# A change to a kernel

A Trainium2 kernel in Tile for eight cores. Each change is traced through the code before it is run; then its result is given, and at the end why.

## The inputs

From the reference program:

~~~python
kernel_name = 'mk_flamingo_gated_d1_seqx_r4_957b65'
~~~

The reference program's inputs, by name, type and shape, before any split over the cores:

~~~text
x: bfloat16 [4, 512, 512]
ctx_2048: bfloat16 [4, 1601, 512]
g_xattn: bfloat16 [1]
g_ffn: bfloat16 [1]
L0_xattn_q_w: bfloat16 [512, 512]
L0_xattn_q_b: bfloat16 [512]
L0_xattn_k_w: bfloat16 [512, 512]
L0_xattn_k_b: bfloat16 [512]
L0_xattn_v_w: bfloat16 [512, 512]
L0_xattn_v_b: bfloat16 [512]
L0_xattn_k_img_w: bfloat16 [512, 512]
L0_xattn_k_img_b: bfloat16 [512]
L0_xattn_v_img_w: bfloat16 [512, 512]
L0_xattn_v_img_b: bfloat16 [512]
L0_xattn_o_w: bfloat16 [512, 512]
L0_xattn_o_b: bfloat16 [512]
L0_xattn_norm_q_w: bfloat16 [512]
L0_xattn_norm_k_w: bfloat16 [512]
L0_xattn_norm_k_img_w: bfloat16 [512]
L0_ffn_w_gate: bfloat16 [512, 8]
L0_ffn_w_gate_up: bfloat16 [8, 512, 512]
L0_ffn_w_down: bfloat16 [8, 256, 512]
L0_ffn_w_sh_gate_up: bfloat16 [512, 2048]
L0_ffn_w_sh_down: bfloat16 [1024, 512]
~~~

## The kernel

This version passes the check below. Lines that stand in the diff are not repeated here, as marked.

~~~python
import concourse.bass as bass
import concourse.tile as tile
from concourse import mybir
from concourse.libnrt import PhysicalAddress, get_dma_mask_from_physical
from concourse.masks import make_identity
from contextlib import ExitStack
F32 = mybir.dt.float32
BF = mybir.dt.bfloat16
AF = mybir.ActivationFunctionType
OP = mybir.AluOpType
H = 512
NH = 16
HD = 32
IMG = 257
TXTH = 672
QC = 128
NC = 2
E = 8
LIM = 76.0
NBO = 7
def input_shard_spec():
    return {
        "x": (("core_a", "core_b"), "hbm", None),
        "ctx_2048": (("core_a", "core_b"), None, None),
    }
def kernel(tc, ins, outs):
    nc = tc.nc
    out = outs[0]
    with ExitStack() as st:
# ... lines 30 to 53 stand in the diff
        ctx = ins["ctx_2048"][0]
        cn_ = pc.tile([128, 8, H], BF, name="cn", tag="big0")
        cn = cn_[:, 0:NBO, :]
        ident = pc.tile([128, 128], BF, name="ident")
        make_identity(nc, ident[:])
        nc.vector.memset(cn[:, NBO - 1, :], 0.0)
        wnat = {}
        def load_w(name, eng):
            nat = pc.tile([128, 4, 512], BF, name="wnat", tag=f"wgu{7 - len(wnat)}")
            eng.dma_start(out=nat[:], in_=ins[name][:, :].rearrange("(o p) c -> p o c", p=128))
            wnat[name] = nat
        names = ["L0_xattn_norm_k_w", "L0_xattn_k_b", "L0_xattn_norm_q_w", "L0_xattn_norm_k_img_w",
                 "L0_xattn_k_img_b", "L0_xattn_v_b", "L0_xattn_v_img_b"]
        NKW, KB, NQW, NKIW, KIB, VB, VIB = range(7)
        vrow = pc.tile([8, H], BF, name="vrow")
        gt = pc.tile([128, 2], BF, name="gt")
        qb_bc = pc.tile([128, H], BF, name="qb_bc")
        ob_bc = pc.tile([128, H], BF, name="ob_bc")
        xs = pc.tile([128, NC, H], BF, name="xs")
        for i, n in enumerate(names):
            nc.scalar.dma_start(out=vrow[i:i + 1, :], in_=ins[n][:].unsqueeze(0))
        nc.scalar.dma_start(out=qb_bc[:], in_=ins["L0_xattn_q_b"][:].partition_broadcast(128))
        nc.scalar.dma_start(out=xs[:], in_=ins["x"][0].rearrange("(t p) c -> p t c", p=128))
        load_w("L0_xattn_k_w", nc.sync)
        nc.sync.dma_start(out=cn[:, 1:6, :], in_=ctx[bass.ds(par * TXTH + IMG, 640), :].rearrange("(b p) c -> p b c", p=128))
        nc.sync.dma_start(out=cn[0:32, 6, :], in_=ctx[bass.ds(par * TXTH + IMG + 640, 32), :])
        load_w("L0_xattn_q_w", nc.sync)
        nc.sync.dma_start(out=cn[64:65, 6, :], in_=ctx[256:257, :])
        nc.sync.dma_start(out=cn[:, 0, :], in_=ctx[bass.ds(par * 128, 128), :])
        load_w("L0_xattn_v_w", nc.sync)
        load_w("L0_xattn_k_img_w", nc.sync)
        load_w("L0_xattn_v_img_w", nc.sync)
        load_w("L0_xattn_o_w", nc.sync)
        nc.gpsimd.dma_start(out=gt[:, 0:1], in_=ins["g_xattn"][:].partition_broadcast(128))
        nc.gpsimd.dma_start(out=gt[:, 1:2], in_=ins["g_ffn"][:].partition_broadcast(128))
# ... lines 89 to 97 stand in the diff
            for j in range(4):
                nc.gpsimd.memset(hs[j * 32:(j + 1) * 32, oc, oc * 4 + j:oc * 4 + j + 1], 1.0)
        V = pc.tile([128, NBO + 1, NH, 33], BF, name="V")
        nc.gpsimd.memset(V[:, 0:6, :, 32:33], 1.0)
        nc.gpsimd.memset(V[:, 6:8, :, :], 0.0)
        nc.gpsimd.memset(V[0:64, 6, :, 32:33], 1.0)
        nc.gpsimd.memset(V[64:65, 7, :, 32:33], 1.0)
        iota = pc.tile([128, E], F32, name="iota")
        nc.gpsimd.iota(iota[:], [[1, E]], base=0, channel_multiplier=0, allow_small_or_imprecise_dtypes=True)
        kk = pc.tile([128, 8, NH], F32, name="kk")
        nc.vector.memset(kk[:, 6:8, :], 0.0)
        sq_ = pc.tile([128, 4, 896], BF, name="sq", tag="big2")
        sq = sq_[:, :, 0:840]
        nc.vector.memset(sq[:, :, 800:840], 0.0)
        ssk = pc.tile([128, 8], F32, name="ssk")
        nc.vector.memset(ssk[:], 1.0)
        nlk = pc.tile([128, 1], F32, name="nlk")
        nc.vector.memset(nlk[:], 0.0)
        nlq = pc.tile([128, 1], F32, name="nlq")
        nc.vector.memset(nlq[:], 0.0)
        tg = pc.tile([128, NC], F32, name="tg")
        nc.scalar.activation(tg[:], gt[:], AF.Tanh)
        cnt = [0]
        def evict(out_, in_):
            cnt[0] += 1
            if cnt[0] % 2 == 0:
                nc.vector.tensor_copy(out_, in_)
            else:
                nc.scalar.copy(out_, in_)
# ... lines 127 to 140 stand in the diff
        def layernorm(dst, src):
            stats = small.tile([128, 6], F32, name="stats", tag="stats")
            nc.vector.bn_stats(stats[:], src)
            mv = small.tile([128, 2], F32, name="mv", tag="mv")
            nc.vector.bn_aggr(mv[:], stats[:])
            ve = small.tile([128, 1], F32, name="ve", tag="ve")
            nc.vector.tensor_scalar_add(ve[:], mv[:, 1:2], 1e-5)
            rs = small.tile([128, 1], F32, name="rs", tag="rs")
            rsqrt(rs[:], ve[:])
# ... lines 150 to 159 stand in the diff
        qsm = pc.tile([128, 4], F32, name="qsm")
        vbs = pc.tile([128, 4], F32, name="vbs")
        cT = pc.tile([128, 4, 1024], BF, name="cT", tag="big1")
        qss = pc.tile([128, NC, NH], F32, name="qss")
        def ctx_t(b):
            rows = 65 if b == 6 else 128
            t = tp_tile()
            for cc in range(4):
                nc.tensor.transpose(t[:, cc * 128:cc * 128 + rows], cn[0:rows, b, cc * 128:(cc + 1) * 128], ident[0:rows, 0:rows])
            evict(cT[:, :, b * 128:b * 128 + rows], t[:, 0:512].rearrange("p (c k) -> p c k", c=4)[:, :, 0:rows])
        def vectors():
            t = tp_tile()
            for oc in range(4):
# ... lines 173 to 189 stand in the diff
                for cc in range(4):
                    nc.tensor.matmul(kp[:, oc:oc + 1], w[:, cc, oc * 128:(oc + 1) * 128], cT[:, cc, 832:833],
# ... lines 192 to 199 stand in the diff
            for i, b in enumerate(blks):
                c0, rows = {6: (768, 32), 7: (768, 65)}.get(b, (b * 128, 128))
                for oc in range(4):
                    nc.tensor.matmul(ssp[0:rows, i * 16:(i + 1) * 16], sq[:, oc, c0:c0 + rows], hs[:, oc, :],
                                     start=first, stop=i == len(blks) - 1 and oc == 3, skip_group_check=True)
                    first = False
            parts, c0 = [], blks[0]
            n = len(blks) - 1
            parts.append((slice(0, 128), slice(c0, c0 + n), ssp[:, 0:n * 16].rearrange("p (b h) -> p b h", h=NH)))
            lr = slice(0, 32) if blks[-1] == 6 else slice(64, 65)
# ... lines 210 to 220 stand in the diff
            if i == 0:
                nc.vector.reduce_max(nrm[:, 0, :], kk[:].rearrange("p b h -> p h b"), axis=mybir.AxisListType.X)
            t = tp_tile()
            nc.tensor.transpose(t[0:NH, 0:128], nrm[:, i, :], ident[:])
            nc.vector.reduce_max(dst[0:NH, :], t[0:NH, 0:128], axis=mybir.AxisListType.X)
        def x_t(c):
            xn = small.tile([128, H], BF, name="xn", tag="xn")
            layernorm(xn[:], xs[:, c, :])
            t = tp_tile()
            for cc in range(4):
                nc.tensor.transpose(t[:, cc * 128:(cc + 1) * 128], xn[:, cc * 128:(cc + 1) * 128], ident[:])
            xnT = small.tile([128, 4, QC], BF, name="xnT", tag="aT")
            evict(xnT[:], t[:, 0:512].rearrange("p (c k) -> p c k", c=4))
            return xnT
# ... lines 235 to 243 stand in the diff
            nc.vector.tensor_scalar_add(ss[:], ss[:], 512e-6)
            rq = small.tile([128, 1], F32, name="rq", tag="rq")
            rsqrt(rq[:], ss[:])
            qn = small.tile([128, H], BF, name="qn", tag="attn")
            nc.vector.tensor_scalar_mul(qn[:], qf[:], rq[:])
            return qn
        def q_t(c, qn):
# ... lines 251 to 265 stand in the diff
            for oc in range(4):
                nc.tensor.matmul(qs_ps[:, 0:NH], sqq[:, oc, :], hs[:, oc, :], start=oc == 0, stop=oc == 3)
            nc.vector.tensor_copy(qss[:, c, :], qs_ps[:, 0:NH])
        def vproj(b, w):
            vp = pp_tile()
            n = 32 if b == 6 else 128
            for cc in range(4):
                nc.tensor.matmul(vp[0:n, :], cT[:, cc, b * 128:b * 128 + n], w[:, cc, :], start=cc == 0, stop=cc == 3)
            evict(V[0:n, b, :, 0:32], vp[0:n, :].rearrange("p (h d) -> p h d", h=NH))
        def vlone(w):
            vp = pp_tile()
# ... lines 277 to 291 stand in the diff
                self.acc, self.fresh, self.queue = {}, {}, []
            def unit(self, kind, g):
                bank, slot = self.banks(kind, g)
                if bank not in self.acc:
# ... lines 296 to 318 stand in the diff
        att0 = Attention(0, lambda kind, g: divmod(kind * 4 + g, 3), 3)
        with tc.manual_schedule(engines={mybir.EngineType.PE}):
            wkT = transpose_w("L0_xattn_k_w")
# ... lines 322 to 361 stand in the diff
                lambda: qsums(0, qT[0]),
                lambda: qsums(1, qT[1]),
# ... lines 364 to 383 stand in the diff
                pa_ = PhysicalAddress.from_phys(me ^ 1)
# ... lines 385 to 399 stand in the diff
        wg = pc.tile([128, 4, E], BF, name="wg")
        nc.sync.dma_start(out=wg[:], in_=ins["L0_ffn_w_gate"][:, :].rearrange("(c p) e -> p c e", p=128))
        nc.sync.dma_start(out=wsg[:], in_=ins["L0_ffn_w_sh_gate_up"][:, :].rearrange("(c p) f -> p c f", p=128))
        nc.sync.dma_start(out=wsd[:], in_=ins["L0_ffn_w_sh_down"][:, :].rearrange("(c p) f -> p c f", p=128))
        wgu = []
        for e in range(E):
            w = pc.tile([128, 4, 512], BF, name=f"wgu{e}", tag=f"wgu{e}")
            nc.sync.dma_start(out=w[:], in_=ins["L0_ffn_w_gate_up"][e].rearrange("(c p) f -> p c f", p=128))
            nc.sync.dma_start(out=wdn[:, e], in_=ins["L0_ffn_w_down"][e].rearrange("(c p) f -> p c f", p=128))
            wgu.append(w)
        def head_t(attn, aT, g):
            t = tb()
            nc.tensor.transpose(t[:, 0:128], attn[:, g * 128:(g + 1) * 128], ident[:])
# ... lines 413 to 424 stand in the diff
                nc.vector.reciprocal(rc[:, 0:n], att0.acc[i][:, 0:n, :, 32:33])
                nc.vector.tensor_tensor(tmp[:, i * 3:i * 3 + n], att0.acc[i][:, 0:n, :, 0:32], rc[:, 0:n].broadcast_to([128, n, 4, HD]), OP.mult)
            attn = small.tile([128, H], BF, name="attn", tag="attn")
            nc.vector.tensor_add(attn[:].rearrange("p (g h d) -> p g h d", g=4, h=4), tmp[:, 0:4], tmp[:, 4:8])
            aT = small.tile([128, 4, QC], BF, name="aT", tag="aT")
            for g in range(4):
                head_t(attn, aT, g)
            return aT
        def attention1():
            attn = small.tile([128, H], BF, name="attn", tag="attn")
# ... lines 435 to 442 stand in the diff
                head_t(attn, aT, g)
            return aT
        def attention_safe(c):
            aT = small.tile([128, 4, QC], BF, name="aT", tag="aT")
            attn = small.tile([128, H], BF, name="attn", tag="attn")
# ... lines 448 to 459 stand in the diff
                    t = tb()
                    for j in range(4):
                        nc.tensor.transpose(t[:, j * 128:(j + 1) * 128], mr[:, j * 128:(j + 1) * 128], ident[:])
                    mq = small.tile([128, 4], F32, name="mq", tag="ls")
                    nc.vector.reduce_max(mq[:], t[:, 0:512].rearrange("p (j k) -> p j k", j=4), axis=mybir.AxisListType.X)
                    mb = small.tile([128, 4], BF, name="mb", tag="comb")
                    nc.vector.tensor_copy(mb[:], mq[:])
                    bc = sp()
                    for j in range(4):
                        nc.tensor.matmul(bc[:, j * 128:(j + 1) * 128], mb[:, j:j + 1].broadcast_to([128, 128]), ident[:], start=True, stop=True)
# ... lines 470 to 487 stand in the diff
                head_t(attn, aT, g)
            return aT
# ... lines 490 to 496 stand in the diff
            o = sp()
            for cc in range(4):
                nc.tensor.matmul(o[:], aT[:, cc, :], woT[:, cc, :], start=cc == 0, stop=cc == 3)
            xb = small.tile([128, H], F32, name="xb", tag="xb")
            nc.vector.scalar_tensor_tensor(xb[:], ob_bc[:], tg[:, 0:1], xs[:, c], OP.mult, OP.add)
            x1 = small.tile([128, H], F32, name="x1", tag="x1")
            nc.vector.scalar_tensor_tensor(x1[:], o[:], tg[:, 0:1], xb[:], OP.mult, OP.add)
            hn = small.tile([128, H], BF, name="hn", tag="xn")
            layernorm(hn[:], x1[:])
            t = tb()
            for cc in range(4):
                nc.tensor.transpose(t[:, cc * 128:(cc + 1) * 128], hn[:, cc * 128:(cc + 1) * 128], ident[:])
            hT = small.tile([128, 4, QC], BF, name="hT", tag="hT")
            nc.vector.tensor_copy(hT[:], t[:, 0:512].rearrange("p (c k) -> p c k", c=4))
            lg = sp()
            for cc in range(4):
                nc.tensor.matmul(lg[:, 0:E], hT[:, cc, :], wg[:, cc, :], start=cc == 0, stop=cc == 3)
            ls = small.tile([128, E], F32, name="ls", tag="ls")
            nc.vector.tensor_copy(ls[:], lg[:, 0:E])
            mx = small.tile([128, E], F32, name="mx", tag="mx")
            mi = small.tile([128, E], mybir.dt.uint32, name="mi", tag="mi")
            nc.vector.max_with_indices(mx[:], mi[:], ls[:])
            mf = small.tile([128, 2], F32, name="mf", tag="mf")
            nc.vector.tensor_copy(mf[:], mi[:, 0:2])
            d = small.tile([128, 1], F32, name="d", tag="d")
            nc.vector.tensor_sub(d[:], mx[:, 0:1], mx[:, 1:2])
            w12 = small.tile([128, 2], F32, name="w12", tag="w12")
            nc.scalar.activation(w12[:, 0:1], d[:], AF.Tanh, scale=0.5)
            nc.vector.tensor_scalar(w12[:, 1:2], w12[:, 0:1], -0.25, 0.25, OP.mult, OP.add)
            nc.vector.tensor_scalar(w12[:, 0:1], w12[:, 0:1], 0.25, 0.25, OP.mult, OP.add)
            cb = small.tile([128, 2, E], F32, name="cb", tag="cb")
            for i in range(2):
                nc.vector.tensor_scalar(cb[:, i], iota[:], mf[:, i:i + 1], w12[:, i:i + 1], OP.is_equal, OP.mult)
            comb = small.tile([128, E], BF, name="comb", tag="comb")
            nc.vector.tensor_add(comb[:], cb[:, 0], cb[:, 1])
            wb = small.tile([128, E, QC], BF, name="wb", tag="wb")
            for half in range(2):
                wp = sp()
                for e in range(4):
                    nc.tensor.matmul(wp[:, e * 128:(e + 1) * 128], comb[:, half * 4 + e:half * 4 + e + 1].broadcast_to([128, 128]), ident[:],
                                     start=True, stop=True)
                nc.vector.tensor_copy(wb[:, half * 4:half * 4 + 4, :], wp[:].rearrange("p (e k) -> p e k", e=4))
            return x1, hT, wb
        units = [("s", i) for i in range(4)] + [("e", e) for e in range(E)]
# ... lines 541 to 547 stand in the diff
                            lhsT = wgu[i][:, cc, fc * 128:(fc + 1) * 128]
                        else:
                            f0 = (fc // 2) * 1024 + (i * 2 + fc % 2) * 128
                            lhsT = wsg[:, cc, f0:f0 + 128]
                        nc.tensor.matmul(gu[:, fc * QC:(fc + 1) * QC], lhsT, hT[:, cc, :], start=cc == 0, stop=cc == 3, skip_group_check=True)
                th = fpool.tile([128, 2 * QC], F32, name="th", tag="th")
                nc.scalar.activation(th[:], gu[:, 0:2 * QC], AF.Tanh, scale=0.5)
                sg = fpool.tile([128, 2 * QC], F32, name="sg", tag="sg")
                nc.vector.scalar_tensor_tensor(sg[:], th[:], 1.0, gu[:, 0:2 * QC], OP.add, OP.mult)
                act = fpool.tile([128, 2, QC], BF, name="act", tag="act")
                if kd == "e":
                    a0 = fpool.tile([128, 2, QC], BF, name="a0", tag="a0")
                    nc.vector.tensor_mul(a0[:].rearrange("p f q -> p (f q)"), gu[:, 2 * QC:], sg[:])
                    nc.vector.tensor_tensor(act[:], a0[:], wb[:, i:i + 1, :].broadcast_to([128, 2, QC]), OP.mult)
                else:
                    nc.vector.scalar_tensor_tensor(act[:].rearrange("p f q -> p (f q)"), sg[:], 0.5, gu[:, 2 * QC:], OP.mult, OP.mult)
                for fc in range(2):
                    wd = wdn[:, i, fc, :] if kd == "e" else wsd[:, i * 2 + fc, :]
                    nc.tensor.matmul(facc[:], act[:, fc, :], wd, start=ui == 0 and fc == 0, stop=ui == len(units) - 1 and fc == 1)
                yield
            mine = small.tile([128, H], BF, name="mine", tag="mine")
            nc.vector.scalar_tensor_tensor(mine[:], facc[:], tg[:, 1:2], x1[:], OP.mult, OP.add)
            return mine
        ov = out[:, :, :].rearrange("b s h -> (b s) h").rearrange("(r t p) h -> p r t h", r=8, p=128)
        def gather(c, mine, extra=False):
            every = pc.tile([128, 8, H], BF, name=f"every{c}", tag=f"big{c}")
            with tc.collective(replica_groups=groups, shared_outs=[every[:]] + ([nallq[:]] if extra else []), sems=2 if extra else 1) as cc_:
                if extra:
                    cc_.remote_dma_broadcast_einops(nallq[:], nlq[:], remote_sem=cc_.sems[1], repeat="R p f -> S p R f")
                cc_.remote_dma_broadcast_einops(every[:], mine[:], remote_sem=cc_.sems[0], repeat="R p f -> S p R f")
                if extra:
                    cc_.wait_inc(cc_.sems[1], 16, acquire=[nallq[:]])
                cc_.wait_inc(cc_.sems[0], 16, acquire=[every[:]])
            nc.sync.dma_start(out=ov[:, :, c], in_=every[:])
        def run(gen):
            try:
                while True:
                    next(gen)
            except StopIteration as stop:
                return stop.value
        a0 = attention0_rest()
        second = attention1()
        ch0 = chain(0, a0)
        first = ffn(0, *ch0)
        step = 0
        while True:
            try:
                next(second)
            except StopIteration as stop:
# ... lines 597 to 603 stand in the diff
        bnd = pc.tile([128, 2], F32, name="bnd")
        nc.vector.reduce_max(bnd[:, 0:1], nallk[:, :, 0], axis=mybir.AxisListType.X)
        nc.vector.reduce_max(bnd[:, 1:2], nallq[:, :, 0], axis=mybir.AxisListType.X)
        bprod = pc.tile([128, 1], BF, name="bprod")
        nc.vector.tensor_mul(bprod[:], bnd[:, 0:1], bnd[:, 1:2])
        t = tb()
        nc.tensor.transpose(t[0:1, 0:128], bprod[:], ident[:])
        bmax = pc.tile([1, 1], F32, name="bmax")
        nc.vector.reduce_max(bmax[:], t[0:1, 0:128], axis=mybir.AxisListType.X)
        flag = pc.tile([1, 1], mybir.dt.int32, name="flag")
        nc.vector.tensor_scalar(flag[:], bmax[:], LIM * LIM, None, OP.is_gt)
        m1 = run(ffn(1, *ch1))
        gather(1, m1)
        unsafe = nc.values_load(flag[0:1, 0:1], min_val=0, max_val=1)
        with tc.If(unsafe != 0):
            for c in range(NC):
                a = attention_safe(c)
                gather(c, run(ffn(c, *chain(c, a))))
~~~

## The check

Each version is built for the chip and then run in the instruction-level simulator with its race detector on. The run must end, and the outputs must be finite and agree with the reference within bounds. A version can fail by a data race, a semaphore race, a deadlock, NaN or inf, wrong values, a read of memory that it has not written, or a refusal by the build. The simulator fills memory that was never written with NaN and refuses most reads of bytes that still belong to an earlier tile. Tile gives a tile its slot at its first write; tiles of one tag take their slots in the order in which the code first writes them, while other ready work may be reordered; a deadlock over slots is found when the kernel is built. The race detector takes semaphore waits and drains, with what follows from them, as order. Queue order serves between TensorE's matmuls and transposes, except in the row-tile case below; on another engine it does not order a compute instruction's write after an earlier compute instruction's read, whatever the distance. It also counts as data races, when nothing orders them, two engines on one PSUM bank and 32-partition quadrant, reads included; two matmuls from different row tiles of one tiling mode into one bank and quadrant; and two Pool instructions in which different Q7 cores both read or both write the same 16 partitions, the cores being counted from each operand's start partition. A wait on an engine's compute instruction covers its earlier compute instructions. Most reads of SBUF or PSUM bytes last written under another tensor's name are refused, padding included.

## Change 1, to the kernel above

~~~diff
--- before.py
+++ after.py
@@ -30,24 +30,33 @@
         pc = st.enter_context(tc.tile_pool(name="const", bufs=1))
         wtp = st.enter_context(tc.tile_pool(name="wtp", bufs=3))
         small = st.enter_context(tc.tile_pool(name="small", bufs=2))
-        ppool = st.enter_context(tc.tile_pool(name="pp", bufs=6))
+        ppool = st.enter_context(tc.tile_pool(name="pp", bufs=4))
         fpool = st.enter_context(tc.tile_pool(name="ff", bufs=2))
-        ps = st.enter_context(tc.tile_pool(name="ps", bufs=4, space=bass.MemoryType.PSUM))
+        ps = st.enter_context(tc.tile_pool(name="ps", bufs=2, space=bass.MemoryType.PSUM))
         pa = st.enter_context(tc.tile_pool(name="pa", bufs=1, space=bass.MemoryType.PSUM))
+        half = []
+        def s_half():
+            if not half:
+                t = ps.tile([128, 2, 512], F32, name="s", tag="s")
+                half.extend([t[:, 1], t[:, 0]])
+            return half.pop()
+        cctr = [0]
         def sp():
-            return ps.tile([128, 512], F32, name="s", tag="s")
+            cctr[0] += 1
+            return pa.tile([128, 512], F32, name="gu", tag=f"acc{1 + cctr[0] % 2}")
         def tb():
-            return ps.tile([128, 1024], BF, name="tb", tag="s")
+            cctr[0] += 1
+            return pa.tile([128, 1024], BF, name="tb", tag=f"acc{1 + cctr[0] % 2}")
         tctr = [0]
-        slots = [(ps, "s"), (pa, "acc0"), (ps, "s"), (pa, "acc1"), (ps, "s"), (pa, "acc2"), (ps, "s"), (pa, "facc")]
+        slots = ["s", "acc0", "s", "acc1", "s", "acc2", "s", "facc"]
+        def pp_tile():
+            tag = slots[tctr[0] % len(slots)]
+            tctr[0] += 1
+            if tag == "s":
+                return s_half()
+            return pa.tile([128, 512], F32, name="pp", tag=tag)[:]
         def tp_tile():
-            pool, tag = slots[tctr[0] % len(slots)]
-            tctr[0] += 1
-            return pool.tile([128, 1024], BF, name="tb", tag=tag)
-        def pp_tile():
-            pool, tag = slots[tctr[0] % len(slots)]
-            tctr[0] += 1
-            return pool.tile([128, 512], F32, name="pp", tag=tag)
+            return pp_tile().bitcast(BF)
         pid = nc.sync.partition_id()
         par = pid % 2
         groups = [list(range(8))]
@@ -89,9 +98,10 @@
         nc.gpsimd.dma_start(out=ob_bc[:], in_=ins["L0_xattn_o_b"][:].partition_broadcast(128))
         negh = pc.tile([128, 16], F32, name="negh")
         nc.vector.memset(negh[:], -0.5)
-        qbd = [pc.tile([128, 4, 4 * QC], BF, name=f"qbd{c}") for c in range(NC)]
-        for c in range(NC):
-            nc.gpsimd.memset(qbd[c][:], 0.0)
+        qbt = [pc.tile([128, 4, 4 * QC], BF, name=f"qbt{c}") for c in range(NC)]
+        qbi = [pc.tile([128, 4, 4 * QC], BF, name=f"qbi{c}") for c in range(NC)]
+        for t_ in qbt + qbi:
+            nc.gpsimd.memset(t_[:], 0.0)
         hs = pc.tile([128, 4, NH], BF, name="hs")
         nc.gpsimd.memset(hs[:], 0.0)
         for oc in range(4):
@@ -127,14 +137,14 @@
         def transpose_w(name):
             nat = wnat[name]
             wT = wtp.tile([128, 4, H], BF, name="wT", tag="wT")
-            for half in range(2):
+            for hf in range(2):
                 t = tp_tile()
-                tv = t[:].rearrange("p (c o k) -> p c o k", c=2, o=4)
+                tv = t.rearrange("p (c o k) -> p c o k", c=2, o=4)
                 for cc in range(2):
                     for oc in range(4):
-                        c0 = (half * 2 + cc) * 128
+                        c0 = (hf * 2 + cc) * 128
                         nc.tensor.transpose(tv[:, cc, oc], nat[:, oc, c0:c0 + 128], ident[:])
-                evict(wT[:, half * 2:half * 2 + 2, :], t[:].rearrange("p (c o) -> p c o", c=2))
+                evict(wT[:, hf * 2:hf * 2 + 2, :], t.rearrange("p (c o) -> p c o", c=2))
             return wT
         def rsqrt(out_, in_, p0=0):
             nc.gpsimd.tensor_tensor(out_, in_, negh[p0:p0 + in_.shape[0], 0:in_.shape[-1]], op=OP.pow)
@@ -150,10 +160,15 @@
             nc.vector.tensor_scalar(dst, src, mv[:, 0:1], rs[:], OP.subtract, OP.mult)
         kT = pc.tile([128, 4, 800], BF, name="kT")
         nc.vector.memset(kk[:, 0:6, :], 0.0)
-        kM = pc.tile([128, 4, 66], BF, name="kM")
-        rk = pc.tile([128, 8], F32, name="rk")
-        rkp = pc.tile([128, 8], F32, name="rkp")
+        kMt = pc.tile([128, 4, 66], BF, name="kMt")
+        kMi = pc.tile([128, 4, 66], BF, name="kMi")
+        nc.gpsimd.memset(kMt[:], 0.0)
+        nc.gpsimd.memset(kMi[:], 0.0)
+        ones = pc.tile([128, 128], BF, name="ones")
+        nc.gpsimd.memset(ones[:], 1.0)
         rk2 = pc.tile([128, 8], F32, name="rk2")
+        qst = pc.tile([128, 4], F32, name="qst")
+        qsi = pc.tile([128, 4], F32, name="qsi")
         nrm = pc.tile([128, 2, NH], BF, name="nrm")
         vcol = pc.tile([128, 4, 8], F32, name="vcol")
         qsc = pc.tile([128, 4], F32, name="qsc")
@@ -173,17 +188,29 @@
                 nc.tensor.transpose(t[:, oc * 8:oc * 8 + 7], vrow[0:7, oc * 128:(oc + 1) * 128], ident[0:7, 0:7])
             nc.vector.tensor_copy(vcol[:, :, 0:7], t[:, 0:32].rearrange("p (o v) -> p o v", v=8)[:, :, 0:7])
             nc.vector.tensor_scalar_mul(qsc[:], vcol[:, :, NQW], float(512.0 / (32.0 ** 0.5)))
+            nc.vector.tensor_mul(qst[:], qsc[:], vcol[:, :, NKW])
+            nc.vector.tensor_mul(qsi[:], qsc[:], vcol[:, :, NKIW])
             nc.vector.tensor_max(qsm[:], vcol[:, :, NKW], vcol[:, :, NKIW])
             nc.vector.scalar_tensor_tensor(qsm[:], vcol[:, :, NKW], -1.0, qsm[:], OP.mult, OP.max)
             nc.vector.scalar_tensor_tensor(qsm[:], vcol[:, :, NKIW], -1.0, qsm[:], OP.mult, OP.max)
+            nc.vector.tensor_mul(qsm[:], qsm[:], qsc[:])
             nc.vector.tensor_add(vbs[:], vcol[:, :, VB], vcol[:, :, VIB])
-        def kproj(w, bi, wi, oc, c0, n):
-            kp = pp_tile()
-            for cc in range(4):
-                nc.tensor.matmul(kp[:, 0:n], w[:, cc, oc * 128:(oc + 1) * 128], cT[:, cc, c0:c0 + n], start=cc == 0, stop=cc == 3)
-            bias = vcol[:, oc, bi:bi + 1]
-            nc.scalar.activation(sq[:, oc, c0:c0 + n], kp[:, 0:n], AF.Square, bias=bias)
-            nc.vector.tensor_scalar(kT[:, oc, c0:c0 + n], kp[:, 0:n], bias, vcol[:, oc, wi:wi + 1], OP.add, OP.mult)
+        def key_scale(c0, n):
+            ss = pp_tile()
+            for oc in range(4):
+                nc.tensor.matmul(ss[:, 0:n], ones[:], sq[:, oc, c0:c0 + n], start=oc == 0, stop=oc == 3)
+            se = small.tile([128, 336], F32, name="se", tag="se")
+            nc.vector.tensor_scalar_add(se[:, 0:n], ss[:, 0:n], 512e-6)
+            rkb = small.tile([128, 336], F32, name="rkb", tag="rkb")
+            nc.gpsimd.tensor_tensor(rkb[:, 0:n], se[:, 0:n], negh[:, 0:1].broadcast_to([128, n]), op=OP.pow)
+            return rkb
+        def kproj(w, bi, oc, c0, n, kp):
+            for cc in range(4):
+                nc.tensor.matmul(kp, w[:, cc, oc * 128:(oc + 1) * 128], cT[:, cc, c0:c0 + n], start=cc == 0, stop=cc == 3, skip_group_check=True)
+            nc.scalar.activation(sq[:, oc, c0:c0 + n], kp, AF.Square, bias=vcol[:, oc, bi:bi + 1])
+        def kstore(bi, kps, rkb, c0, n):
+            for oc in range(4):
+                nc.vector.scalar_tensor_tensor(kT[:, oc, c0:c0 + n], kps[oc], vcol[:, oc, bi:bi + 1], rkb[:, 0:n], OP.add, OP.mult)
         def klone(w):
             kp = pp_tile()
             for oc in range(4):
@@ -192,8 +219,11 @@
                                      start=cc == 0, stop=cc == 3, skip_group_check=True)
             kb = small.tile([128, 4], F32, name="kb", tag="mq")
             nc.vector.tensor_add(kb[:], kp[:, 0:4], vcol[:, :, KIB])
-            nc.vector.tensor_mul(kM[:, :, 64], kb[:], vcol[:, :, NKIW])
             nc.vector.tensor_mul(sq[:, :, 832], kb[:], kb[:])
+            return kb
+        def klone_store(kb):
+            rkb = key_scale(832, 1)
+            nc.vector.tensor_scalar_mul(kMi[:, :, 64], kb[:], rkb[:, 0:1])
         def ksums(blks):
             ssp = pp_tile()
             first = True
@@ -210,11 +240,8 @@
             parts.append((lr, slice(blks[-1], blks[-1] + 1), ssp[lr, n * 16:(n + 1) * 16].rearrange("p (b h) -> p b h", h=NH)))
             for r, cs, src in parts:
                 nc.vector.reduce_sum(ssk[r, cs], src, axis=mybir.AxisListType.X)
-            for r, cs, src in parts:
                 nc.vector.tensor_scalar_add(ssk[r, cs], ssk[r, cs], 512e-6)
-                rsqrt(rk[r, cs], ssk[r, cs], r.start)
-            for r, cs, src in parts:
-                nc.vector.tensor_mul(rk2[r, cs], rk[r, cs], rk[r, cs])
+                nc.vector.reciprocal(rk2[r, cs], ssk[r, cs])
                 w = cs.stop - cs.start
                 nc.vector.tensor_tensor(kk[r, cs, :], src, rk2[r, cs].unsqueeze(2).broadcast_to([r.stop - r.start, w, NH]), OP.mult)
         def norm_max(i, dst):
@@ -235,9 +262,9 @@
         def qproj(c, xnT, wqT):
             q_ps = pp_tile()
             for cc in range(4):
-                nc.tensor.matmul(q_ps[:], xnT[:, cc, :], wqT[:, cc, :], start=cc == 0, stop=cc == 3)
+                nc.tensor.matmul(q_ps, xnT[:, cc, :], wqT[:, cc, :], start=cc == 0, stop=cc == 3)
             qf = small.tile([128, H], F32, name="qf", tag="xb")
-            nc.vector.tensor_add(qf[:], q_ps[:], qb_bc[:])
+            nc.vector.tensor_add(qf[:], q_ps, qb_bc[:])
             ss = small.tile([128, 1], F32, name="ss", tag="ss")
             junk = small.tile([128, H], BF, name="junk", tag="xn")
             nc.scalar.activation(junk[:], qf[:], AF.Square, accum_out=ss[:])
@@ -251,15 +278,17 @@
             t = tp_tile()
             for oc in range(4):
                 nc.tensor.transpose(t[:, oc * 128:(oc + 1) * 128], qn[:, oc * 128:(oc + 1) * 128], ident[:])
-            qT = small.tile([128, 4, QC], BF, name="qT", tag="hT")
-            nc.vector.tensor_tensor(qT[:], t[:, 0:512].rearrange("p (o k) -> p o k", o=4), qsc[:].unsqueeze(2).broadcast_to([128, 4, QC]), OP.mult)
-            for j in range(4):
-                sl = slice(j * 32, (j + 1) * 32)
-                nc.vector.tensor_copy(qbd[c][sl, :, j * QC:(j + 1) * QC], qT[sl])
-            return qT
-        def qsums(c, qT):
-            qw = small.tile([128, 4, QC], F32, name="qw", tag="x1")
-            nc.vector.tensor_tensor(qw[:], qT[:], qsm[:].unsqueeze(2).broadcast_to([128, 4, QC]), OP.mult)
+            tv = t[:, 0:512].rearrange("p (o k) -> p o k", o=4)
+            for qb, w, eng in ((qbt, qst, nc.vector), (qbi, qsi, nc.gpsimd)):
+                qT = small.tile([128, 4, QC], BF, name="qT", tag="hT")
+                nc.vector.tensor_tensor(qT[:], tv, w[:].unsqueeze(2).broadcast_to([128, 4, QC]), OP.mult)
+                for j in range(4):
+                    sl = slice(j * 32, (j + 1) * 32)
+                    eng.tensor_copy(qb[c][sl, :, j * QC:(j + 1) * QC], qT[sl])
+            qw = small.tile([128, 4, QC], BF, name="qw", tag="qw")
+            nc.vector.tensor_tensor(qw[:], tv, qsm[:].unsqueeze(2).broadcast_to([128, 4, QC]), OP.mult)
+            return qw
+        def qsums(c, qw):
             sqq = small.tile([128, 4, QC], BF, name="sqq", tag="wb")
             nc.scalar.activation(sqq[:], qw[:], AF.Square)
             qs_ps = pp_tile()
@@ -277,15 +306,16 @@
             for cc in range(4):
                 nc.tensor.matmul(vp[0:65, :], cT[:, cc, 768:833], w[:, cc, :], start=cc == 0, stop=cc == 3)
             nc.scalar.copy(V[64:65, 7, :, 0:32], vp[64:65, :].rearrange("p (h d) -> p h d", h=NH))
-        for t_ in (rk, rkp):
-            nc.vector.memset(t_[:], 1.0)
         kTp = pc.tile([128, 4, 800], BF, name="kTp")
         Vp = pc.tile([128, NBO, NH, 33], BF, name="Vp")
-        rkm = pc.tile([128, 1], F32, name="rkm")
-        own = {b: (kT, [(V, b, int(b == 0))], rk[:, b:b + 1], 128, b) for b in range(6)}
-        partner = {b: (kTp, [(Vp, b, int(b == 0))], rkp[:, b:b + 1], 128, b) for b in range(6)}
-        mixed = (kM, [(V, 6, 0), (V, 7, 1)], rkm[0:65, :], 65, 0)
+        own = {b: ([(kT, qbt if b else qbi)], [(V, b, int(b == 0))], 128, b) for b in range(6)}
+        partner = {b: ([(kTp, qbt if b else qbi)], [(Vp, b, int(b == 0))], 128, b) for b in range(6)}
+        mixed = ([(kMt, qbt), (kMi, qbi)], [(V, 6, 0), (V, 7, 1)], 65, 0)
         blocks = list(own.values()) + list(partner.values()) + [mixed]
+        def scores(dst, blk, g, c):
+            ks, vl, rows, b = blk
+            for i, (kt, qb) in enumerate(ks):
+                nc.tensor.matmul(dst, kt[:, g, b * 128:b * 128 + rows], qb[c][:, g, :], start=i == 0, stop=i == len(ks) - 1)
         class Attention:
             def __init__(self, c, banks, lag):
                 self.c, self.banks, self.lag = c, banks, lag
@@ -296,23 +326,29 @@
                     self.acc[bank] = pa.tile([128, 3, 4, 33], F32, name="acc", tag=f"acc{bank % 3}")
                     self.fresh[bank] = True
                 return bank, self.acc[bank][:, slot]
-            def step(self, blk, g, last=False):
-                kt, vl, sc, rows, b = blk
-                sc_ps = sp()
-                nc.tensor.matmul(sc_ps[0:rows, :], kt[:, g, b * 128:b * 128 + rows], qbd[self.c][:, g, :], start=True, stop=True)
-                P = ppool.tile([128, 4 * QC], BF, name="P", tag="P")
-                nc.scalar.activation(P[0:rows, :], sc_ps[0:rows, :], AF.Exp, scale=sc)
-                self.queue.append((P, vl, rows, g, last))
+            def step(self, todo, last=False):
+                rows = todo[0][0][2]
+                if len(todo) == 2:
+                    sc_ps = ps.tile([128, 2, 512], F32, name="s", tag="s")
+                else:
+                    sc_ps = s_half().unsqueeze(1)
+                n = len(todo)
+                for i, (blk, g) in enumerate(todo):
+                    scores(sc_ps[0:rows, i], blk, g, self.c)
+                P = ppool.tile([128, 2, 4 * QC], BF, name="P", tag="P")
+                nc.scalar.activation(P[0:rows, 0:n], sc_ps[0:rows, 0:n], AF.Exp)
+                self.queue.append((P, todo, last))
                 if len(self.queue) > self.lag:
                     self.pv()
             def pv(self):
-                P, vl, rows, g, last = self.queue.pop(0)
-                for vt, vb, kind in vl:
-                    bank, acc = self.unit(kind, g)
-                    for j in range(4):
-                        nc.tensor.matmul(acc[:, j, :], P[0:rows, j * QC:(j + 1) * QC], vt[0:rows, vb, g * 4 + j, :],
-                                         start=self.fresh[bank], stop=last, skip_group_check=True)
-                        self.fresh[bank] = False
+                P, todo, last = self.queue.pop(0)
+                for i, ((ks, vl, rows, b), g) in enumerate(todo):
+                    for vt, vb, kind in vl:
+                        bank, acc = self.unit(kind, g)
+                        for j in range(4):
+                            nc.tensor.matmul(acc[:, j, :], P[0:rows, i, j * QC:(j + 1) * QC], vt[0:rows, vb, g * 4 + j, :],
+                                             start=self.fresh[bank], stop=last, skip_group_check=True)
+                            self.fresh[bank] = False
             def flush(self):
                 while self.queue:
                     self.pv()
@@ -322,40 +358,64 @@
             for b in [1, 2, 3, 4, 5, 6]:
                 ctx_t(b)
             vectors()
-            for c0 in (128, 464):
-                for oc in range(4):
-                    kproj(wkT, KB, NKW, oc, c0, 336)
+            half.clear()
+            tctr[0] = 0
+            kA = [pp_tile()[:, 0:336] for _ in range(4)]
+            for oc in range(4):
+                kproj(wkT, KB, oc, 128, 336, kA[oc])
+            kB = []
+            for oc in range(2):
+                kB.append(pp_tile()[:, 0:336])
+                kproj(wkT, KB, oc, 464, 336, kB[oc])
+            rkb = key_scale(128, 336)
+            kstore(KB, kA, rkb, 128, 336)
+            for oc in range(2, 4):
+                kB.append(pp_tile()[:, 0:336])
+                kproj(wkT, KB, oc, 464, 336, kB[oc])
             wqT = transpose_w("L0_xattn_q_w")
+            rkb = key_scale(464, 336)
+            kstore(KB, kB, rkb, 464, 336)
             xnT = [x_t(0), None]
             qn = [qproj(0, xnT[0], wqT), None]
-            ksums([1, 2, 3, 4, 5, 6])
+            wvT = transpose_w("L0_xattn_v_w")
             xnT[1] = x_t(1)
-            wvT = transpose_w("L0_xattn_v_w")
             ctx_t(0)
+            qT = [None, None]
+            vproj(1, wvT)
+            qT[0] = q_t(0, qn[0])
             qn[1] = qproj(1, xnT[1], wqT)
-            qT = [None, None]
-            qT[0] = q_t(0, qn[0])
-            vproj(1, wvT)
-            slots[:] = [(pa, "facc"), (ps, "s")]
+            vproj(2, wvT)
+            slots[:] = ["facc", "s"]
             hold = {}
             def late_t(key, name):
                 hold[key] = transpose_w(name)
             def late_q(c):
                 qT[c] = q_t(c, qn[c])
+            def late_ki():
+                kp = pp_tile()
+                hold["kp"] = [kp[:, oc * 128:(oc + 1) * 128] for oc in range(4)]
+                for oc in range(4):
+                    kproj(hold["ki"], KIB, oc, 0, 128, hold["kp"][oc])
+            def late_ks():
+                rkb = key_scale(0, 128)
+                kstore(KIB, hold["kp"], rkb, 0, 128)
+            def late_kl():
+                hold["kb"] = klone(hold["ki"])
             fill = [
+                lambda: vproj(3, wvT),
                 lambda: late_t("ki", "L0_xattn_k_img_w"),
-                lambda: vproj(2, wvT),
-                lambda: [kproj(hold["ki"], KIB, NKIW, oc, 0, 128) for oc in (0, 1)],
-                lambda: [kproj(hold["ki"], KIB, NKIW, oc, 0, 128) for oc in (2, 3)],
-                lambda: klone(hold["ki"]),
-                lambda: vproj(3, wvT),
-                lambda: ksums([0, 7]),
                 lambda: vproj(4, wvT),
+                late_ki,
                 lambda: late_t("vi", "L0_xattn_v_img_w"),
+                late_ks,
                 lambda: vproj(5, wvT),
+                late_kl,
                 lambda: vproj(6, wvT),
+                lambda: klone_store(hold["kb"]),
                 lambda: vproj(0, hold["vi"]),
                 lambda: vlone(hold["vi"]),
+                lambda: ksums([1, 2, 3, 4, 5, 6]),
+                lambda: ksums([0, 7]),
                 lambda: norm_max(0, nlk),
                 lambda: late_q(1),
                 lambda: late_t("o", "L0_xattn_o_w"),
@@ -364,20 +424,19 @@
             ]
             for b in (1, 2, 3, 4, 5, 0):
                 for g in range(4):
-                    att0.step(own[b], g)
+                    att0.step([(own[b], g)])
                     if fill:
                         fill.pop(0)()
             nc.vector.tensor_max(nrm[:, 1, :], qss[:, 0, :], qss[:, 1, :])
             norm_max(1, nlq)
             woT = hold["o"]
-        nc.vector.tensor_copy(kM[:, :, 0:32], kT[:, :, 768:800])
+        nc.vector.tensor_copy(kMt[:, :, 0:32], kT[:, :, 768:800])
         nallk = pc.tile([128, 8, 1], F32, name="nallk")
         nallq = pc.tile([128, 8, 1], F32, name="nallq")
-        with tc.collective(replica_groups=groups, shared_outs=[kTp[:], Vp[:], rkp[:], nallk[:]], sems=4) as cc_:
+        with tc.collective(replica_groups=groups, shared_outs=[kTp[:], Vp[:], nallk[:]], sems=3) as cc_:
             pairs = [
                 (0, kTp[:].rearrange("p b k -> p (b k)"), kT[:].rearrange("p b k -> p (b k)")),
-                (1, rkp[:], rk[:]),
-                (2, Vp[:].rearrange("p b h d -> p (b h d)"), V[:, 0:NBO].rearrange("p b h d -> p (b h d)")),
+                (1, Vp[:].rearrange("p b h d -> p (b h d)"), V[:, 0:NBO].rearrange("p b h d -> p (b h d)")),
             ]
             for arm in tc.SwitchCoreId([mybir.EngineType.Pool], n=128):
                 me = int(arm) % 128
@@ -385,15 +444,12 @@
                 mask = get_dma_mask_from_physical(me, me ^ 1)
                 for i, dst, src in pairs:
                     cc_.remote_dma(dst, src, remote_sem=cc_.sems[i], pid=pa_.pnc, routing_id=pa_.rid, dma_engine_mask=mask)
-            cc_.remote_dma_broadcast_einops(nallk[:], nlk[:], remote_sem=cc_.sems[3], repeat="R p f -> S p R f")
-            cc_.wait_inc(cc_.sems[3], 16, acquire=[nallk[:]])
-            for (i, dst, src), tl in zip(pairs, (kTp, rkp, Vp)):
+            cc_.remote_dma_broadcast_einops(nallk[:], nlk[:], remote_sem=cc_.sems[2], repeat="R p f -> S p R f")
+            cc_.wait_inc(cc_.sems[2], 16, acquire=[nallk[:]])
+            for (i, dst, src), tl in zip(pairs, (kTp, Vp)):
                 cc_.wait_inc(cc_.sems[i], 16, acquire=[tl[:]])
-        nc.vector.tensor_copy(kM[:, :, 32:64], kTp[:, :, 768:800])
+        nc.vector.tensor_copy(kMt[:, :, 32:64], kTp[:, :, 768:800])
         nc.vector.tensor_copy(V[32:64, 6, :, :], Vp[0:32, 6, :, :])
-        nc.vector.tensor_copy(rkm[0:32, :], rk[0:32, 6:7])
-        nc.vector.tensor_copy(rkm[32:64, :], rkp[0:32, 6:7])
-        nc.vector.tensor_copy(rkm[64:65, :], rk[64:65, 7:8])
         wdn = pc.tile([128, E, 2, 512], BF, name="wdn")
         wsg = pc.tile([128, 4, 2048], BF, name="wsg")
         wsd = pc.tile([128, 8, 512], BF, name="wsd")
@@ -413,12 +469,12 @@
             nc.vector.tensor_scalar_add(aT[:, g, :], t[:, 0:128], vbs[:, g:g + 1])
         def attention0_rest():
             for b in (1, 2, 3, 4, 5, 0):
-                for g in range(4):
-                    att0.step(partner[b], g)
-            for g in range(4):
-                att0.step(mixed, g, last=True)
+                for g in (0, 2):
+                    att0.step([(partner[b], g), (partner[b], g + 1)])
+            for g in (0, 2):
+                att0.step([(mixed, g), (mixed, g + 1)], last=True)
             att0.flush()
-            tmp = pc.tile([128, 9, 4, HD], F32, name="tmp9", tag="tmp9")
+            tmp = pc.tile([128, 9, 4, HD], F32, name="tmp9", tag="big2")
             for i in range(3):
                 n = 3 if i < 2 else 2
                 rc = small.tile([128, 3, 4, 1], F32, name="rc", tag="rc")
@@ -435,8 +491,8 @@
             aT = small.tile([128, 4, QC], BF, name="aT", tag="aT")
             att = Attention(1, lambda kind, g: (3 * g, kind), 2)
             for g in range(4):
-                for i, blk in enumerate(blocks):
-                    att.step(blk, g, last=i == len(blocks) - 1)
+                for i in range(0, len(blocks), 2):
+                    att.step([(blk, g) for blk in blocks[i:i + 2]], last=i == len(blocks) - 1)
                     yield
                 att.flush()
                 normalise(attn, att.acc[3 * g], g)
@@ -448,12 +504,13 @@
             for g in range(4):
                 m = pc.tile([128, 2, 512], F32, name="m", tag="big2")
                 nc.vector.memset(m[:], -3.0e38)
-                for bi, (kt, vl, sc, rows, b) in enumerate(blocks):
-                    s = sp()
-                    nc.tensor.matmul(s[0:rows, :], kt[:, g, b * 128:b * 128 + rows], qbd[c][:, g, :], start=True, stop=True)
+                for blk in blocks:
+                    vl, rows = blk[1], blk[2]
+                    s = s_half()
+                    scores(s[0:rows, :], blk, g, c)
                     parts = [(slice(0, 64), 0), (slice(64, 65), 1)] if len(vl) == 2 else [(slice(0, 128), vl[0][2])]
                     for sl, kind in parts:
-                        nc.vector.scalar_tensor_tensor(m[sl, kind, :], s[sl, :], sc[sl], m[sl, kind, :], OP.mult, OP.max)
+                        nc.vector.tensor_tensor(m[sl, kind, :], s[sl, :], m[sl, kind, :], OP.max)
                 for kind in range(2):
                     mr = ppool.tile([128, 512], BF, name="mr", tag="P")
                     nc.vector.tensor_copy(mr[:], m[:, kind, :])
@@ -470,18 +527,19 @@
                     nc.vector.tensor_copy(m[:, kind, :], bc[:])
                 acc = pa.tile([128, 3, 4, 33], F32, name="acc", tag="acc0")
                 first = True
-                for bi, (kt, vl, sc, rows, b) in enumerate(blocks):
-                    s = sp()
-                    nc.tensor.matmul(s[0:rows, :], kt[:, g, b * 128:b * 128 + rows], qbd[c][:, g, :], start=True, stop=True)
-                    P = ppool.tile([128, 4 * QC], BF, name="P", tag="P")
+                for bi, blk in enumerate(blocks):
+                    vl, rows = blk[1], blk[2]
+                    s = s_half()
+                    scores(s[0:rows, :], blk, g, c)
+                    P = ppool.tile([128, 2, 4 * QC], BF, name="P", tag="P")
                     sh = small.tile([128, 512], F32, name="sh", tag="xb")
                     parts = [(slice(0, 64), 0), (slice(64, 65), 1)] if len(vl) == 2 else [(slice(0, 128), vl[0][2])]
                     for sl, kind in parts:
-                        nc.vector.scalar_tensor_tensor(sh[sl, :], s[sl, :], sc[sl], m[sl, kind, :], OP.mult, OP.subtract)
-                    nc.scalar.activation(P[0:rows, :], sh[0:rows, :], AF.Exp)
+                        nc.vector.tensor_tensor(sh[sl, :], s[sl, :], m[sl, kind, :], OP.subtract)
+                    nc.scalar.activation(P[0:rows, 0], sh[0:rows, :], AF.Exp)
                     for j in range(4):
                         for vt, vb, kind in vl:
-                            nc.tensor.matmul(acc[:, kind, j, :], P[0:rows, j * QC:(j + 1) * QC], vt[0:rows, vb, g * 4 + j, :],
+                            nc.tensor.matmul(acc[:, kind, j, :], P[0:rows, 0, j * QC:(j + 1) * QC], vt[0:rows, vb, g * 4 + j, :],
                                              start=first, stop=bi == len(blocks) - 1, skip_group_check=True)
                             first = False
                 normalise(attn, acc, g)
@@ -490,7 +548,7 @@
         def normalise(attn, acc, g):
             rc = small.tile([128, 3, 4, 1], F32, name="rc", tag="rc")
             nc.vector.reciprocal(rc[:, 0:2], acc[:, 0:2, :, 32:33])
-            tmp = pc.tile([128, 2, 4, HD], F32, name="tmp", tag="tmp9")
+            tmp = pc.tile([128, 2, 4, HD], F32, name="tmp", tag="big2")
             nc.vector.tensor_tensor(tmp[:], acc[:, 0:2, :, 0:32], rc[:, 0:2].broadcast_to([128, 2, 4, HD]), OP.mult)
             nc.vector.tensor_add(attn[:, g * 128:(g + 1) * 128].rearrange("p (h d) -> p h d", h=4), tmp[:, 0], tmp[:, 1])
         def chain(c, aT):
@@ -541,7 +599,7 @@
         def ffn(c, x1, hT, wb):
             facc = pa.tile([128, 512], F32, name="facc", tag="facc")
             for ui, (kd, i) in enumerate(units):
-                gu = pa.tile([128, 512], F32, name="gu", tag=f"acc{1 + ui % 2}")
+                gu = sp()
                 for fc in range(4):
                     for cc in range(4):
                         if kd == "e":
@@ -597,7 +655,7 @@
                 a1 = stop.value
                 break
             step += 1
-            if step % 6 == 0:
+            if step % 3 == 0:
                 next(first)
         ch1 = chain(1, a1)
         gather(0, run(first), extra=True)
~~~

### Trace

1. The diff, in order.
- Pools: `pp` 6 to 4 buffers, each P doubled; `ps` 4 one-bank slots to 2 two-bank slots, handed out in halves by `s_half`. `sp`/`tb` move to tags acc1/acc2. `slots` becomes a list of tags.
- `qbd` splits into `qbt`/`qbi`; `transpose_w` follows the views.
- `kM` splits into `kMt`/`kMi`; `ones`, `qst` and `qsi` are new; `rk`, `rkp` and `rkm` go.
- `key_scale`, `kproj`, `kstore` and `klone_store`: the key scale is folded into kT, so score PSUM is held until the scale is known.
- `ksums` takes a reciprocal; `q_t` makes two scaled copies and `qw`.
- `scores`, `step` and `pv` handle pairs of blocks.
- The PE section is reordered, with `half.clear()`, `tctr[0] = 0` and a new `fill` list.
- Collective: `rkp` goes, and 4 semaphores become 3.
- tmp9/tmp move to tag big2; `attention_safe` loses `sc`; `gu = sp()`; the interleave goes from 6 to 3.

2. PSUM space. `ps` is 2 × 4 KiB, four banks; `pa` has acc0, acc1, acc2 and facc, four more. Eight banks, which fits exactly.

3. SBUF space, per partition in bytes. Tags big0–2: 8192+8192+7168 = 23552. wgu 32768, wdn+wsg+wsd 40960, qbt/qbi 16384, kT+kTp 12800, V+Vp 15840, vrow+qb+ob+xs 5120; the small constants, `ones` and kMt/kMi included, about 3200. That makes about 150600. wtp 12288. `small` at two buffers, se and rkb at 1344 and qw at 1024 included, is about 30600. ff 6144, pp 8192. The total is near 207900, against about 212992 usable on trn2. It fits by roughly 5 KB on the printed tiles.

4. First trips after the reset. `half` is empty and `tctr` is 0. kA takes indices 0–3: S1 half 0, acc0, S1 half 1, acc1. kB takes 4 and 5: S2 half 0, acc2. `key_scale` takes 6: S2 half 1. Are the next slots free? Index 7 is facc, and index 8 opens S3, which needs S1 released; `kstore(KB, kA, ...)` is already issued and needs only the earlier `key_scale`. `transpose_w` takes 9 (acc0) and 10 (S3 half 1), and the second `key_scale` takes 11 (acc1), freed by the same kstore. No wait points forward.

5. Continuing: x_t(0) 12, qproj(0) 13, the v transpose 14 and 15, x_t(1) 16, ctx_t(0) 17, vproj(1) 18, q_t(0) 19, qproj(1) 20, vproj(2) 21. Index 12 opens S4 over S2, whose readers (kB0 and the sum) are read before it in code order. Each of the other tiles is consumed by its own helper. `tctr` is now 22.

6. `slots[:] = ["facc", "s"]`: even counts give facc, odd counts give a half. Running `fill`, one entry per step:
- `vproj(3)`: 22, facc.
- `late_t("ki")`: 23 half, 24 facc.
- `vproj(4)`: 25 half.
- `late_ki`: 26, facc. This is `kp`.
- `late_t("vi")`: 27 half, 28 facc.
- `late_ks`: its `key_scale` takes 29, a half.

7. Who frees the facc tile of count 26? `late_ki` runs `kproj`, whose Square on ScalarE reads `kp`; but `hold["kp"]` is read again by `kstore(KIB, hold["kp"], rkb, 0, 128)` in `late_ks`. `pa` has `bufs=1`, so the tile of count 28 (the second half of the `L0_xattn_v_img_w` transpose) cannot be first written until that kstore has read `kp`.

8. Can kstore run before the transpose? It multiplies by `rkb`, which comes from `se`, which comes from the matmuls `nc.tensor.matmul(ss[:, 0:n], ones[:], sq[:, oc, c0:c0 + n], ...)` of count 29. These stand behind the transpose of count 28 in TensorE's code order. The whole stretch is inside `with tc.manual_schedule(engines={mybir.EngineType.PE})`, which by its name and argument keeps PE in the written order. So: transpose 28 waits for the release of `kp`; the release waits for kstore; kstore waits for `key_scale`; `key_scale` waits in the PE order behind transpose 28. A cycle.

9. Is the parity right? The calls from the reset to the slot switch: kA 4, kB 4, key_scale 2, transposes 2×2, x_t 2, qproj 2, ctx_t 1, vproj 2, q_t 1. That is 22, even. `kproj` no longer takes a tile, and the steps of att0 call `s_half` directly, so they do not move `tctr`. Count 26 is therefore facc and 28 is facc again. Had `kp` fallen on a half, the tag would not have collided at 28; it does not.

10. Remaining places. The four column groups of `kp` share one bank, each with `start` at cc 0; each group ends before the next begins, and the Trainium skill's PSUM page says a start clears bits, not data, so finished columns stand. The same holds for `klone`.

11. att0's accumulators keep acc0–2 until `attention0_rest` reads them into tmp; `tb()` in `head_t` comes after those reads. att1 uses bank 3g, always acc0, so acc1/acc2 are free for `sp`/`tb`.

12. tmp9 on big2 follows sq, whose last readers are the `ksums` calls; in `attention_safe`, m is last read before `normalise` writes tmp. `kMi` columns other than 64 are zero from `nc.gpsimd.memset(kMi[:], 0.0)`, and `kMt` column 64 likewise, so the mixed scores sum properly.

13. GpSimd operands: `eng.tensor_copy(qb[c]...)` reads qT in SBUF, and the pow reads se in SBUF, not PSUM. Legal.

14. Weighing. The arithmetic and memory re-layout hold up on the printed lines. The one-buffer facc tag is requested at count 28 while the tile of count 26 still awaits a reader that depends on later PE work. With PE held to the written order this does not depend on timing, and it is met while building. The forecast is a deadlock over slots; the remaining doubt is whether the manual schedule might let `key_scale` overtake.

Verdict before the run: it deadlocks (chance of passing: 6 in 100).

### Result

The version deadlocked.

~~~text
concourse.bass_interp.DeadlockException: Deadlock detected!
Tile wgu2_1210 (needed by I-1211, InstDMACopy from kernel.py::463) is waiting for a slot of tag 'wgu2' (without tag= or offset=, a tile's tag is its name) of pool 'const' (bufs=1); all of that tag's slots are held by wnat_152.
Tile wgu3_1213 (needed by I-1214, InstDMACopy from kernel.py::463) is waiting for a slot of tag 'wgu3' (without tag= or offset=, a tile's tag is its name) of pool 'const' (bufs=1); all of that tag's slots are held by wnat_150.
Tile pp_597 (needed by I-598, InstMatmult from kernel.py::146) is waiting for a slot of tag 'facc' of pool 'pa' (bufs=1); all of that tag's slots are held by pp_558.
If the tiles on a line above must be live at the same time, raise bufs= for their tag or give some of them another tag.
Core 0, ins I-599, InstMatmult from kernel.py::146 deadlocked waiting for instruction I-598, InstMatmult from kernel.py::146 to start in instruction I-599
Core 0, ins I-600, InstMatmult from kernel.py::146 deadlocked waiting for instruction I-598, InstMatmult from kernel.py::146 to start in instruction I-600
Core 0, ins I-602, InstMatmult from kernel.py::146 deadlocked waiting for instruction I-598, InstMatmult from kernels/tile_own_2
~~~

## Trying a fix

Steps 7 and 8 found it. The third tile line shows it: pp_558 is the facc tile of count 26, and pp_597 is count 28, first written by I-598 at the line 146 transpose. The wgu2 and wgu3 lines follow from it. The repair puts late_ks before that transpose.

~~~diff
--- before.py
+++ after.py
@@ -407,6 +407,6 @@
                 lambda: vproj(4, wvT),
                 late_ki,
+                late_ks,
                 lambda: late_t("vi", "L0_xattn_v_img_w"),
-                late_ks,
                 lambda: vproj(5, wvT),
                 late_kl,
~~~

key_scale now takes count 27, a half, and kstore reads kp before the transpose takes 28 (facc) and 29. Every later count keeps its parity, and 46 halves are handed out from the reset to the end of the PE section, so none is left over there. No space is added. The remaining risk is a race that the deadlock hid, likeliest in the Pool copies into qbi over its memset. Chance of passing: 77 in 100.

The patched version passed the check.

The run confirms that the order of these two entries was the whole fault, and the race feared in the Pool copies into `qbi` did not appear; the patched version was not run on a chip. The patch cures the fault and keeps the whole change. It gives up the `vi` transpose as TensorE work between `late_ki` and `late_ks`. Giving `kp` a PSUM tag that nothing else asks for meanwhile would be another place to mend, but no run tested it.

## Why change 1 failed

The rule: a tag with one buffer gives its slot to the next tile only after the old tile's last use, and TensorE work inside `tc.manual_schedule(engines={mybir.EngineType.PE})` keeps its written order. Before the change `kproj` took its own tile and read it in the same call, through the Square and the `tensor_scalar` into `kT`, so freeing it needed no TensorE work written after the next tile's first write.

On a chip. The build stops while the instructions are being ordered, so no program exists and nothing reaches a chip.

The trace in hindsight. The forecast was right. Steps 7 and 8 decided it, with the parity count in step 9. In step 1 "score PSUM" is a slip, since the PSUM held until the scale is known is that of the key projection (`kps` in `kstore`). Step 8 read the PE order from the name and argument of `manual_schedule`; the deadlock, and the pass once `late_ks` alone was moved, settle the doubt in step 14 whether `key_scale` might overtake. The trace did not foresee the wgu2 and wgu3 lines, which only follow from the stuck transposes. It named no second fault, and the patched version passed without another mend.

To carry over. When a change makes a PSUM tile outlive the helper that filled it, count the rotation to the tile that next needs its slot (with one buffer, the next tile of its tag), and check that no TensorE work needed to free the slot is written after that later tile's first TensorE write in a fixed PE order.
